# Multi-head attention with slope bias, then a gated feed-forward, each normalised

A Trainium2 kernel in raw Bass, and a series of changes to it. Each change is traced through the code, then its result is given.

The kernel runs attention over 32 batches of 256 tokens with 16 heads, then a gated feed-forward over chunks of 512 tokens; hand-placed semaphores order the five engines. Each step of the attention loop overlaps several batches: the tensor engine writes scores for the row maxima of batch t + 1 into `ps_a` and scores for the softmax of batch t into `ps_b`. The vector engine reduces `ps_a` to `negmax`, and the maxima are transposed, split into a high and a low part and sent by DMA into two rows of `q_stack`. The scalar engine takes the exponential of `ps_b` into `probs`, and `pv` multiplies four heads at a time with `v_aug` into `ps_o`, one 32-partition quadrant per head. `copy_o` moves the sums to `o_sb`, after which they are transposed, normalised, projected, added to the input and layer-normalised.

## The inputs

The reference program's inputs, by name, type and shape:

~~~text
L0_attn_x: float32 [32, 256, 128]
L0_attn_wq: float32 [128, 128]
L0_attn_wk: float32 [128, 128]
L0_attn_wv: float32 [128, 128]
L0_attn_wo: float32 [128, 128]
L0_attn_bo: float32 [128]
L0_ffn_w1_w: float32 [512, 128]
L0_ffn_w1_s: float32 [512]
L0_ffn_w2_w: float32 [512, 128]
L0_ffn_w2_s: float32 [512]
L0_ffn_h1_w: float32 [512, 512]
L0_ffn_h1_s: float32 [512]
L0_ffn_h2_w: float32 [512, 512]
L0_ffn_h2_s: float32 [512]
L0_ffn_w3_w: float32 [128, 512]
L0_ffn_w3_s: float32 [128]
~~~

## The kernel

This version passes the check below. Parts that the changes do not touch are left out, as marked.

~~~python
from contextlib import ExitStack
import numpy as np
import concourse.bass as bass
from concourse import mybir
F32 = mybir.dt.float32
F32R = mybir.dt.float32r
BF16 = mybir.dt.bfloat16
ACT = mybir.ActivationFunctionType
ALU = mybir.AluOpType
AX_X = mybir.AxisListType.X
AX_XY = mybir.AxisListType.XY
P = 128
BATCH = 32
SEQ = 256
D = 128
HEADS = 16
DH = D // HEADS
BLK = SEQ // P
HALF = HEADS // 2
GROUP = 4
VCOLS = 32
HID = 512
KT = HID // P
CHUNK = 512
CB = CHUNK // P
CHUNKS = BATCH * SEQ // CHUNK
EPS = 1e-5
N_PIECES = 8
DMA = 16
STACK = 3 * DH
MROW = P - 2
KA = MROW
STEPS_T = (MROW - STACK - 4) // BLK
CORNER = P - STEPS_T
QH, QL, KH, KL = range(4)
def slopes():
    start = 2.0 ** (-2.0 ** (-(np.log2(HEADS) - 3)))
    return [float(np.float32(start * start ** i)) for i in range(HEADS)]
def runs(n_or_value):
    return not isinstance(n_or_value, int) or n_or_value > 0
def wait(eng, sem, value):
    if runs(value):
        eng.wait_ge(sem, value)
def wait_apart(eng, sem, value, passed):
    wait(eng, sem, value)
    if not isinstance(value, int):
        eng.sem_inc(passed, 1)
A_BANK = [1 if h == 3 else (h - 4) % HEADS % 3 for h in range(HEADS)]
def a_released(b, h):
    before = [g for g in range(h - HEADS, h) if A_BANK[g % HEADS] == A_BANK[h]][-1]
    return b * HEADS + before + 1
def live(index, count):
    return not isinstance(index, int) or 0 <= index < count
def drive(eng, step, first, loop_from, loop_to, last, unroll):
    for t in range(first, loop_from):
        step(t, t % 2)
    with eng.Fori(0, (loop_to - loop_from) // unroll, 1) as i:
        for u in range(unroll):
            step(i * unroll + (loop_from + u), (loop_from + u) % 2)
    for t in range(loop_to, last + 1):
        step(t, t % 2)
def attention(nc, wts, x, xT, wqT, wkT, wvT, woT, bo, qscale, ident, corner, rows, x1_dram, qk_dram, raw_w, lo_max):
    slope = slopes()
    with ExitStack() as ctx:
        def sb(name, shape, dt=F32):
            return ctx.enter_context(nc.sbuf_tensor(name, shape, dt))
        def sem(name):
            return ctx.enter_context(nc.semaphore(name))
# ... lines 69 to 76 left out
        minus_half = sb("minus_half", [P, BLK])
        qk_stack = [sb(f"qk_stack{i}", [P, 2, HEADS, SEQ], F32R) for i in range(2)]
        q_stack, k_stack = ([tile[:, n, :, :] for tile in qk_stack] for n in range(2))
        probs = sb("probs", [P, HALF, BLK * SEQ])
        v_aug = [sb(f"v_aug{i}", [P, BLK, HEADS, VCOLS]) for i in range(2)]
        xT_sb = [sb(f"xT_sb{i}", [P, SEQ]) for i in range(2)]
        qk_sb = sb("qk_sb", [P, 4, SEQ], F32R)
        x_sb = [sb(f"x_sb{i}", [P, BLK, D]) for i in range(2)]
        xb_sb = [sb(f"xb_sb{i}", [P, BLK, D]) for i in range(2)]
        negmax = sb("negmax", [P, 2, HALF, BLK])
        mrow_hi = [sb(f"mrow_hi{i}", [BLK * HALF, P], F32R) for i in range(2)]
        mrow_lo = [sb(f"mrow_lo{i}", [BLK * HALF, P], F32R) for i in range(2)]
        o_sb = sb("o_sb", [P, HEADS // GROUP, SEQ])
        recip = sb("recip", [P, BLK, HEADS])
        o_norm = sb("o_norm", [P, BLK, D])
        oT_sb = sb("oT_sb", [P, SEQ])
        res = [sb(f"res{i}", [P, BLK, D]) for i in range(2)]
        bn6 = sb("bn6", [P, BLK, 6])
        meanvar = [sb(f"meanvar{i}", [P, BLK, 2]) for i in range(2)]
        vareps = sb("vareps", [P, BLK])
        rstd = sb("rstd", [P, BLK])
        x1_sb = [sb(f"x1_sb{i}", [P, BLK, D]) for i in range(2)]
        raw = sb("raw", [P, 2, 2, HID])
        ps_a = [ctx.enter_context(nc.psum_tensor(f"ps_a{i}", [P, 512], F32)) for i in range(3)]
        ps_b = [ctx.enter_context(nc.psum_tensor(f"ps_b{i}", [P, 512], F32)) for i in range(2)]
        ps_o = ctx.enter_context(nc.psum_tensor("ps_o", [P, 2, SEQ], F32))
        ps_m = [ctx.enter_context(nc.psum_tensor(f"ps_m{i}", [P, 512], F32)) for i in range(2)]
        passed = {e: sem(f"passed_{e}") for e in ("sp", "dve", "pool")}
        qk_const_landed = sem("qk_const_landed")
        const_landed = sem("const_landed")
        const_set = sem("const_set")
        rows_landed = sem("rows_landed")
        rows_laid = sem("rows_laid")
        v_laid = sem("v_laid")
        xT_landed, x_landed = sem("xT_landed"), sem("x_landed")
        qk_done, qk_hi, qk_lo = sem("qk_done"), sem("qk_hi"), sem("qk_lo")
        spilled = sem("spilled")
        stacked = [sem(f"stacked{i}") for i in range(2)]
        v_done, v_copied = sem("v_done"), sem("v_copied")
        scores_a, max_done = sem("scores_a"), sem("max_done")
        mT_done, m_hi, m_lo = sem("mT_done"), sem("m_hi"), sem("m_lo")
        m_landed = [sem(f"m_landed{i}") for i in range(2)]
        scores_b, exp_done = sem("scores_b"), sem("exp_done")
        pv_done, o_copied = sem("pv_done"), sem("o_copied")
        o_turned, recip_done, normed = sem("o_turned"), sem("recip_done"), sem("normed")
        oT_done, oT_copied = sem("oT_done"), sem("oT_copied")
        wo_done, res_done = sem("wo_done"), sem("res_done")
# ... lines 124 to 136 left out
        def raw_piece(n):
            return raw[:, n % 2, 0:pieces[n][2].shape[1], 0:pieces[n][2].shape[2]]
        N_CONST, N_QK_CONST = 5, 3
        STEPS = dict(first=-2, loop_from=3, loop_to=BATCH - 3, last=BATCH, unroll=2)
        FIRST = STEPS["first"]
        block = ctx.enter_context(nc.Block())
        @block.sync
        def _(sp):
# ... lines 145 to 152 left out
            sp.dma_start(x_sb[0][:], x[0].rearrange("(a p) d -> p a d", p=P)).then_inc(x_landed, DMA)
            def stack(b, par, hf):
                heads = slice(hf * HALF, (hf + 1) * HALF)
                sp.dma_start(qk_stack[par][0:STACK, :, heads, :].bitcast(F32),
                             qk_dram[par, :, :, :, heads, :].rearrange("n r d h t -> (r d) n h t")).then_inc(stacked[hf], DMA)
            def spill(par):
                src = qk_sb[:].bitcast(F32)
                flat = qk_dram[par].rearrange("n r d h t -> (d h) (n r) t")
                sp.dma_start(flat[:, 1:5, :], src).then_inc(spilled, DMA)
                sp.dma_start(flat[:, 0:6:5, :], src[:, QH:KL:KH, :]).then_inc(spilled, DMA)
            def max_rows(b, par, hf):
                wait_apart(sp, m_lo, b * 2 + hf + 1, passed["sp"])
                for r, src in enumerate((mrow_hi[hf], mrow_lo[hf])):
                    dst = q_stack[par][MROW + r:MROW + r + 1, hf * HALF:(hf + 1) * HALF, :]
                    sp.dma_start(dst.bitcast(F32).rearrange("p h (b q) -> p (h b) q", b=BLK),
                                 src[:].bitcast(F32)).then_inc(m_landed[hf], DMA)
            def step(t, s):
                if live(t + 1, BATCH):
                    wait_apart(sp, spilled, (t + 2) * 2 * DMA, passed["sp"])
                    wait_apart(sp, scores_b, t * HEADS, passed["sp"])
                    stack(t + 1, 1 - s, 1)
                if live(t, BATCH):
                    max_rows(t, s, 1)
                if live(t - 2, BATCH):
                    wait_apart(sp, x1_done, t - 1, passed["sp"])
                    wait_apart(sp, x1_stored, (t - 2) * DMA, passed["sp"])
                    sp.dma_start(x1_dram[t - 2], x1_sb[s][:]).then_inc(x1_stored, DMA)
                if live(t + 3, BATCH) and live(t + 1, BATCH):
                    wait_apart(sp, v_done, t + 2, passed["sp"])
                    wait_apart(sp, xT_landed, (t + 3) * DMA, passed["sp"])
                    sp.dma_start(xT_sb[1 - s][:], xT[t + 3]).then_inc(xT_landed, DMA)
                if live(t + 2, BATCH):
                    wait_apart(sp, qk_lo, (t + 2) * 2 + 2, passed["sp"])
                    if live(t, BATCH):
                        wait_apart(sp, stacked[0], (t + 1) * DMA, passed["sp"])
                        wait_apart(sp, stacked[1], (t + 1) * DMA, passed["sp"])
                    spill(s)
                    wait_apart(sp, spilled, (t + 3) * 2 * DMA, passed["sp"])
                    if live(t, BATCH):
                        wait_apart(sp, scores_b, t * HEADS + HALF, passed["sp"])
                    if isinstance(t, int) and t < 0:
                        sp.wait_ge(rows_laid, 2 * (t + 3))
                    stack(t + 2, s, 0)
                if live(t + 1, BATCH):
                    max_rows(t + 1, 1 - s, 0)
                if live(t + 1, BATCH) and live(t, BATCH):
                    wait_apart(sp, xb_done, t, passed["sp"])
                    wait_apart(sp, x_landed, (t + 1) * DMA, passed["sp"])
                    sp.dma_start(x_sb[1 - s][:], x[t + 1].rearrange("(a p) d -> p a d", p=P)).then_inc(x_landed, DMA)
            drive(sp, step, **STEPS)
# ... lines 203 to 205 left out
            sp.wait_ge(x1_stored, BATCH * DMA)
        @block.tensor
        def _(pe):
            def add_corner(ps):
                out = ps[:].rearrange("p (b c) -> p b c", c=P)[:, 0:4:3, STEPS_T:P]
                return pe.matmul(out, idb_sb[:], corner_sb[:], start=False, stop=True, skip_group_check=True)
            def score_max(b, par, h):
                if h % HALF == 0:
                    wait(pe, stacked[h // HALF], (b + 1) * DMA)
                wait(pe, max_done, a_released(b, h))
                ps = ps_a[A_BANK[h]]
                for qb in range(BLK):
                    pe.matmul(ps[:, qb * SEQ:(qb + 1) * SEQ], q_stack[par][0:KA, h, qb * P:(qb + 1) * P],
                              k_stack[par][0:KA, h, :], start=(qb == 0), stop=False, skip_group_check=True)
            def score_exp(b, par, h):
                if h % HALF == 0:
                    wait(pe, m_landed[h // HALF], (b + 1) * 2 * DMA)
                wait(pe, exp_done, b * HEADS + h - 1)
                ps = ps_b[h % 2]
                for kb in range(BLK):
                    pe.matmul(ps[:, kb * SEQ:(kb + 1) * SEQ], k_stack[par][:, h, kb * P:(kb + 1) * P],
                              q_stack[par][:, h, :], start=(kb == 0), stop=False, skip_group_check=True)
            def pv(b, par, j):
                if j == 0:
                    wait(pe, v_copied, b + 1)
                wait(pe, exp_done, b * HEADS + GROUP * (j + 1))
                if j % 2 == 0:
                    wait(pe, o_copied, b * 2 + j // 2)
                for kb in range(BLK):
                    for g in range(GROUP):
                        h = j * GROUP + g
                        mm = pe.matmul(ps_o[VCOLS * g:VCOLS * (g + 1), j % 2, :],
                                       v_aug[par][:, kb, h, :], probs[:, h % HALF, kb * SEQ:(kb + 1) * SEQ],
                                       start=(kb == 0), stop=(kb == BLK - 1), skip_group_check=True)
                mm.then_inc(pv_done, 1)
            def turn_max(b, hf):
                wait(pe, max_done, b * HEADS + (hf + 1) * HALF)
                pe.transpose(ps_m[0][0:BLK * HALF, 0:P], negmax[:, hf, :, :].rearrange("p h a -> p (h a)"),
                             id_sb[:]).then_inc(mT_done, 1)
            def turn_o(b, qb):
                wait(pe, o_copied, b * 2 + 2)
                for j in range(HEADS // GROUP):
                    mm = pe.transpose(ps_m[qb][:, j * P:(j + 1) * P], o_sb[:, j, qb * P:(qb + 1) * P], id_sb[:])
                mm.then_inc(o_turned, 1)
            def step(t, s):
                if isinstance(t, int) and t == FIRST + 1:
                    pe.wait_ge(const_landed, N_CONST * DMA)
                    pe.wait_ge(const_set, 2)
                for k in range(HEADS):
                    if live(t + 1, BATCH):
                        score_max(t + 1, 1 - s, k)
                    if live(t, BATCH):
                        score_exp(t, s, k)
                    if live(t + 1, BATCH):
                        add_corner(ps_a[A_BANK[k]]).then_inc(scores_a, 1)
                    if live(t, BATCH):
                        add_corner(ps_b[k % 2]).then_inc(scores_b, 1)
                        if k >= 5 and k % GROUP == 1:
                            pv(t, s, k // GROUP - 1)
                    if k == 1 and live(t - 1, BATCH):
                        pv(t - 1, 1 - s, 3)
                    if k == 1 and live(t, BATCH):
                        wait(pe, m_lo, t * 2 + 1)
                        turn_max(t, 1)
                    if k == 2 and live(t + 1, BATCH):
# ... lines 271 to 275 left out
                        for tb in range(BLK):
                            mm = pe.matmul(ps_m[1][:, tb * D:(tb + 1) * D], xT_sb[1 - s][:, tb * P:(tb + 1) * P], wv_sb[:],
                                           start=True, stop=True)
                        mm.then_inc(v_done, 1)
                    if k == 3 and live(t + 2, BATCH):
                        wait(pe, xT_landed, (t + 3) * DMA)
# ... lines 282 to 287 left out
                        for n, w in enumerate((wq_sb, wk_sb)):
                            mm = pe.matmul(ps_m[0][:, n * SEQ:(n + 1) * SEQ], w[:], xT_sb[s][:], start=True, stop=True)
                        mm.then_inc(qk_done, 1)
                    if k == 6 and live(t - 1, BATCH):
                        if live(t + 2, BATCH):
# ... lines 293 to 304 left out
                    if k == 10 and live(t - 1, BATCH):
                        wait(pe, normed, (t - 1) * 2 + 2)
                        for qb in range(BLK):
                            mm = pe.transpose(ps_m[1][:, qb * P:(qb + 1) * P], o_norm[:, qb, :], id_sb[:])
                        mm.then_inc(oT_done, 1)
                    if k == 9 and live(t + 1, BATCH):
                        if live(t - 1, BATCH):
# ... lines 312 to 315 left out
                    if k == 12 and live(t - 1, BATCH):
                        wait(pe, oT_copied, t)
                        for qb in range(BLK):
                            mm = pe.matmul(ps_m[1][:, qb * D:(qb + 1) * D], oT_sb[:, qb * P:(qb + 1) * P], wo_sb[:],
                                           start=True, stop=True)
                        mm.then_inc(wo_done, 1)
            drive(pe, step, **STEPS)
        @block.scalar
        def _(act):
            def max_hi(b, hf):
                wait(act, mT_done, b * 2 + hf + 1)
                wait(act, m_landed[hf], b * 2 * DMA)
                nc.scalar.activation(mrow_hi[hf][:], ps_m[0][0:BLK * HALF, 0:P], ACT.Copy).then_inc(m_hi, 1)
            def copy_o(b, hf):
                wait(act, pv_done, b * 4 + hf * 2 + 2)
                wait(act, o_turned, b * 2)
                nc.scalar.activation(o_sb[:, 2 * hf:2 * hf + 2, :], ps_o[:], ACT.Copy).then_inc(o_copied, 1)
            def step(t, s):
                for k in range(HEADS):
                    if live(t, BATCH):
                        wait(act, scores_b, t * HEADS + k + 1)
                        if k % GROUP == 0:
                            wait(act, pv_done, t * 4 + k // GROUP - 1)
                        nc.scalar.activation(probs[:, k % HALF, :], ps_b[k % 2][:], ACT.Exp,
                                             scale=slope[k]).then_inc(exp_done, 1)
                    if k == 1 and live(t, BATCH):
                        max_hi(t, 1)
                    if k == 2 and live(t - 1, BATCH):
                        copy_o(t - 1, 1)
                    if k == 3 and live(t + 1, BATCH):
                        wait(act, v_done, t + 2)
                        wait(act, pv_done, t * 4)
                        if isinstance(t, int) and t < 1:
                            act.wait_ge(v_laid, 4)
                        nc.scalar.activation(v_aug[1 - s][:, :, :, 0:DH],
                                             ps_m[1][:, 0:BLK * D].rearrange("p (a h d) -> p a h d", a=BLK, d=DH),
                                             ACT.Copy).then_inc(v_copied, 1)
                    if k == 4 and live(t + 2, BATCH):
                        wait(act, qk_done, t + 3)
                        wait(act, spilled, (t + 2) * 2 * DMA)
                        nc.scalar.activation(qk_sb[:, QH, :], ps_m[0][:, 0:SEQ], ACT.Copy,
                                             scale=qscale_sb[:, 0:1]).then_inc(qk_hi, 1)
                        nc.scalar.activation(qk_sb[:, KH, :], ps_m[0][:, SEQ:2 * SEQ], ACT.Copy).then_inc(qk_hi, 1)
                    if k == 10 and live(t + 1, BATCH):
                        max_hi(t + 1, 0)
                    if k == 10 and live(t - 1, BATCH):
                        wait(act, oT_done, t)
                        wait(act, wo_done, t - 1)
                        nc.scalar.activation(oT_sb[:], ps_m[1][:, 0:SEQ], ACT.Copy).then_inc(oT_copied, 1)
                    if k == 10 and live(t, BATCH):
                        copy_o(t, 0)
                if isinstance(t, int):
                    for n, at in enumerate(piece_step):
                        if at == t:
                            act.wait_ge(raw_landed[n % 2], (n // 2 + 1) * DMA)
                            nc.scalar.activation(pieces[n][0], raw_piece(n), ACT.Copy).then_inc(raw_hi, 1)
                    if t == FIRST:
                        nc.scalar.activation(qk_stack[1][:, 1, :, :],
                                             rows_sb[:, 1, :].unsqueeze(1).broadcast_to([P, HEADS, SEQ]),
                                             ACT.Copy).then_inc(rows_laid, 1)
            act.wait_ge(rows_landed, DMA)
            nc.scalar.activation(qk_stack[0][:, 1, :, :], rows_sb[:, 1, :].unsqueeze(1).broadcast_to([P, HEADS, SEQ]),
                                 ACT.Copy).then_inc(rows_laid, 1)
            act.wait_ge(qk_const_landed, N_QK_CONST * DMA)
            drive(act, step, **STEPS)
        @block.vector
        def _(dve):
            dve.wait_ge(rows_landed, DMA)
            nc.vector.tensor_copy(qk_stack[0][:, 0, :, :], rows_sb[:, 0, :].unsqueeze(1).broadcast_to([P, HEADS, SEQ])
                                  ).then_inc(rows_laid, 1)
            dve.wait_ge(const_landed, N_CONST * DMA)
            nc.vector.tensor_copy(idb_sb[:], id_sb[:]).then_inc(const_set, 1)
            nc.vector.tensor_copy(corner_sb[:], corner_f[:].unsqueeze(1).broadcast_to([P, BLK, CORNER])).then_inc(const_set, 1)
            def max_lo(b, hf):
                wait(dve, m_hi, b * 2 + hf + 1)
                nc.vector.tensor_tensor(mrow_lo[hf][:], ps_m[0][0:BLK * HALF, 0:P], mrow_hi[hf][:].bitcast(F32),
                                        ALU.subtract).then_inc(m_lo, 1)
            def normalise(b, qb):
                quad = ps_m[qb][:].rearrange("p (h c) -> p h c", c=VCOLS)
                wait(dve, o_turned, b * 2 + qb + 1)
                nc.vector.reciprocal(recip[:, qb, :], quad[:, :, DH]).then_inc(recip_done, 1)
                wait(dve, oT_done, b)
                wait(dve, recip_done, b * 2 + qb + 1)
                nc.vector.tensor_tensor(o_norm[:, qb, :].rearrange("p (h d) -> p h d", d=DH), quad[:, :, 0:DH],
                                        recip[:, qb, :].unsqueeze(2).broadcast_to([P, HEADS, DH]),
                                        ALU.mult).then_inc(normed, 1)
            def step(t, s):
                for k in range(HEADS):
                    if live(t + 1, BATCH):
                        wait(dve, scores_a, (t + 1) * HEADS + k + 1)
                        if k % HALF == 0:
                            wait(dve, mT_done, (t + 1) * 2 + k // HALF - 1)
                        nc.vector.tensor_reduce(negmax[:, k // HALF, k % HALF, :],
                                                ps_a[A_BANK[k]][:].rearrange("p (b c) -> p b c", b=BLK), AX_X, ALU.max,
                                                negate=True).then_inc(max_done, 1)
                    if k == 2 and live(t, BATCH):
                        max_lo(t, 1)
                    if k == 5 and live(t + 2, BATCH):
                        wait(dve, qk_hi, (t + 3) * 2)
                        nc.vector.scalar_tensor_tensor(
                            out=qk_sb[:, QL, :], in0=ps_m[0][:, 0:SEQ], scalar=qscale_sb[:, 0:1],
                            in1=qk_sb[:, QH, :].bitcast(F32), op0=ALU.mult, op1=ALU.subtract).then_inc(qk_lo, 1)
                        nc.vector.tensor_tensor(qk_sb[:, KL, :], ps_m[0][:, SEQ:2 * SEQ], qk_sb[:, KH, :].bitcast(F32),
                                                ALU.subtract).then_inc(qk_lo, 1)
                    if k in (7, 8) and live(t - 1, BATCH):
                        normalise(t - 1, k - 7)
                    if k == 10 and live(t + 1, BATCH):
                        max_lo(t + 1, 0)
                    if k == 13 and live(t - 1, BATCH):
                        wait(dve, wo_done, t)
                        wait(dve, xb_done, t)
                        wait(dve, x1_done, t - 2)
                        r = res[1 - s]
                        nc.vector.tensor_tensor(r[:].rearrange("p a d -> p (a d)"), ps_m[1][:, 0:BLK * D],
                                                xb_sb[1 - s][:].rearrange("p a d -> p (a d)"), ALU.add).then_inc(res_done, 1)
                        wait(dve, res_done, t)
                        for a in range(BLK):
                            nc.vector.bn_stats(bn6[:, a, :], res[1 - s][:, a, :]).then_inc(bn_done, 1)
                    if k == 14 and live(t - 1, BATCH):
                        wait_apart(dve, bn_done, t * BLK, passed["dve"])
                        for a in range(BLK):
                            nc.vector.bn_aggr(meanvar[1 - s][:, a, :], bn6[:, a, :]).then_inc(stats_done, 1)
                if isinstance(t, int):
                    for n, at in enumerate(piece_step):
                        if at == t:
                            hi, lo, _ = pieces[n]
                            dve.wait_ge(raw_hi, n + 1)
                            nc.vector.tensor_tensor(lo, raw_piece(n), hi.bitcast(F32), ALU.subtract).then_inc(raw_split, 1)
                            dve.wait_ge(raw_split, n + 1)
                            nc.vector.tensor_reduce(lo_max[:, n:n + 1], lo.bitcast(F32), AX_XY, ALU.max,
                                                    apply_absolute_value=True).then_inc(lo_seen, 1)
                    if t == FIRST:
                        nc.vector.tensor_copy(qk_stack[1][:, 0, :, :],
                                              rows_sb[:, 0, :].unsqueeze(1).broadcast_to([P, HEADS, SEQ])
                                              ).then_inc(rows_laid, 1)
            drive(dve, step, **STEPS)
        @block.gpsimd
        def _(pool):
            for i in range(2):
                nc.gpsimd.memset(v_aug[i][:, :, :, DH + 1:VCOLS], 0.0).then_inc(v_laid, 1)
                nc.gpsimd.memset(v_aug[i][:, :, :, DH:DH + 1], 1.0).then_inc(v_laid, 1)
            nc.gpsimd.memset(minus_half[:], -0.5).then_inc(eps_done, 1)
            bo_b = bo_sb[:].unsqueeze(1).broadcast_to([P, BLK, D])
            def step(t, s):
                if live(t, BATCH):
                    if isinstance(t, int) and t == 0:
                        pool.wait_ge(const_landed, N_CONST * DMA)
                    wait(pool, x_landed, (t + 1) * DMA)
                    wait(pool, res_done, t - 1)
                    nc.gpsimd.tensor_tensor(xb_sb[s][:], x_sb[s][:], bo_b, ALU.add).then_inc(xb_done, 1)
                if live(t - 1, BATCH):
                    mv = meanvar[1 - s]
                    wait_apart(pool, stats_done, t * BLK, passed["pool"])
                    nc.gpsimd.tensor_scalar(vareps[:], mv[:, :, 1], EPS, None, ALU.add).then_inc(eps_done, 1)
                    wait(pool, eps_done, t + 1)
                    nc.gpsimd.tensor_tensor(rstd[:], vareps[:], minus_half[:], ALU.pow).then_inc(rstd_done, 1)
                    wait(pool, rstd_done, t)
                    wait_apart(pool, x1_stored, (t - 2) * DMA, passed["pool"])
                    for a in range(BLK):
                        ins = nc.gpsimd.tensor_scalar(x1_sb[1 - s][:, a, :], res[1 - s][:, a, :], mv[:, a, 0:1],
                                                      rstd[:, a:a + 1], ALU.subtract, ALU.mult)
                    ins.then_inc(x1_done, 1)
                if isinstance(t, int):
                    for n, at in enumerate(piece_step):
                        if at == t:
                            if n >= 2:
                                pool.wait_ge(raw_split, n - 1)
                            nc.gpsimd.dma_start(raw_piece(n), pieces[n][2]).then_inc(raw_landed[n % 2], DMA)
            drive(pool, step, **STEPS)
def ffn(nc, wts, scales, ident, x1_dram, out, lo_max):
    (w1h, w1l), (w2h, w2l), (h1h, h1l), (h2h, h2l), (w3h, w3l) = wts
    with ExitStack() as ctx:
        def sb(name, shape, dt=F32):
            return ctx.enter_context(nc.sbuf_tensor(name, shape, dt))
        def sem(name):
            return ctx.enter_context(nc.semaphore(name))
# ... lines 492 to 514 left out
        ps_r = [ctx.enter_context(nc.psum_tensor(f"ps_r{i}", [P, 512], F32)) for i in range(4)]
        ps_s = [ctx.enter_context(nc.psum_tensor(f"ps_s{i}", [P, 512], F32)) for i in range(2)]
        ps_y = ctx.enter_context(nc.psum_tensor("ps_y", [P, 512], F32))
        ps_x = ctx.enter_context(nc.psum_tensor("ps_x", [P, 512], F32))
# ... lines 519 to 530 left out
        STEPS = dict(first=-2, loop_from=3, loop_to=CHUNKS - 3, last=CHUNKS, unroll=1)
        FIRST = STEPS["first"]
        block = ctx.enter_context(nc.Block())
        def tokens(dram, c):
            return dram[c].rearrange("a p d -> p a d")
        x1_c = x1_dram.rearrange("(c n) p a d -> c p n a d", n=CHUNK // SEQ)
        out_c = out.rearrange("(c n) (a p) d -> c p n a d", n=CHUNK // SEQ, p=P)
        NB = CHUNK // SEQ
        @block.sync
        def _(sp):
# ... lines 541 to 544 left out
            def load(dst, c, signal):
                for n in range(NB):
                    sp.dma_start(dst[:, n * BLK:(n + 1) * BLK, :], x1_c[c, :, n, :, :]).then_inc(signal, DMA)
            load(x_in, 0, xin_landed)
            def step(c, s):
                if live(c - 2, CHUNKS):
                    wait_apart(sp, out_done, c - 1, passed["sp"])
                    for n in range(NB):
                        sp.dma_start(out_c[c - 2, :, n, :, :], y_out[:, n * BLK:(n + 1) * BLK, :]).then_inc(out_stored, DMA)
                if live(c - 1, CHUNKS):
                    wait_apart(sp, res_done, c - 1, passed["sp"])
                    load(x_res, c - 1, xres_landed)
                if live(c + 3, CHUNKS):
                    wait_apart(sp, xT_done, c + 3, passed["sp"])
                    load(x_in, c + 3, xin_landed)
            drive(sp, step, **STEPS)
# ... lines 561 to 565 left out
        def _(pe):
            def product(ps, o, wh, wl, ah, al, kt, ready=None):
                for k in range(kt):
                    if ready is not None:
                        ready(k)
                    w_hi = wh[:, k, o * P:(o + 1) * P]
                    a_hi, a_lo = (ah[:, k, :], al[:, k, :]) if kt > 1 else (ah[:], al[:])
                    pe.matmul(ps[:], w_hi, a_hi, start=(k == 0), stop=False)
                    if wl is not None:
                        pe.matmul(ps[:], wl[:, k, o * P:(o + 1) * P], a_hi, start=False, stop=False)
                    mm = pe.matmul(ps[:], w_hi, a_lo, start=False, stop=(k == kt - 1))
                return mm
            def step(c, s, lows):
                if live(c, CHUNKS):
                    for o in range(KT):
                        wait(pe, gelu3_done, (c - 1) * KT + o + 1)
                        ready = (lambda k: wait(pe, g1_lo, c * KT + k + 1)) if o == 0 else None
                        product(ps_r[o], o, h1h, lows["h1"], g1h, g1l, KT, ready).then_inc(l2_done, 1)
                if live(c - 1, CHUNKS):
                    wait(pe, res_done, c - 1)
                    product(ps_y, 0, w3h, lows["w3"], g3h, g3l, KT,
                            lambda k: wait(pe, g3_lo, (c - 1) * KT + k + 1)).then_inc(l4_done, 1)
                if live(c + 1, CHUNKS):
                    wait(pe, x_lo, c + 2)
                    for o in range(KT):
                        wait(pe, silu_done, (c + 1) * KT + o - 1)
                        product(ps_s[o % 2], o, w1h, lows["w1"], xh, xl, 1).then_inc(silu_in, 1)
                        if live(c, CHUNKS):
                            wait(pe, gelu2_done, c * KT + o + 1)
                        product(ps_r[o], o, w2h, lows["w2"], xh, xl, 1).then_inc(up_in, 1)
                if live(c + 2, CHUNKS):
                    wait(pe, xin_landed, (c + 3) * NB * DMA)
                    wait(pe, x_lo, c + 2)
                    if isinstance(c, int) and c == FIRST:
                        pe.wait_ge(consts2, 6 * DMA)
                    for a in range(CB):
                        mm = pe.transpose(ps_x[:, a * P:(a + 1) * P], x_in[:, a, :], id_sb[:])
                    mm.then_inc(xT_done, 1)
                if live(c - 1, CHUNKS):
                    wait(pe, y_copied, c)
                    for a in range(CB):
                        mm = pe.transpose(ps_y[:, a * P:(a + 1) * P], y_sb[:, a * P:(a + 1) * P], id_sb[:])
                    mm.then_inc(y_turned, 1)
                if live(c, CHUNKS):
                    for o in range(KT):
                        if live(c + 1, CHUNKS):
                            wait(pe, gate_done, (c + 1) * KT + o + 1)
                        else:
                            wait(pe, gelu2_done, c * KT + o + 1)
                        ready = (lambda k: wait(pe, g2_lo, c * KT + k + 1)) if o == 0 else None
                        product(ps_r[o], o, h2h, lows["h2"], g2h, g2l, KT, ready).then_inc(l3_done, 1)
            pe.wait_ge(ones_set, 1)
            pe.wait_ge(lo_marked, 1)
            pe.matmul(ps_y[:, 0:N_PIECES], ones[:], has_lo[:], start=True, stop=True).then_inc(lo_counted, 1)
            pe.wait_ge(flag_set, 1)
            any_lo = pe.value_load(flag[:].bitcast(mybir.dt.int32))
# ... lines 622 to 627 left out
        def _(act):
            def gelus(c, layer, in_done, out_hi, prev_use, lo_done, done):
                for o in range(KT):
                    wait(act, in_done, c * KT + o + 1)
                    wait(act, lo_done, c * KT + o - 1)
                    if o == 0 and prev_use is not None:
                        wait(act, *prev_use)
                    scale = sc[:, 2 + layer, o:o + 1]
                    nc.scalar.activation(gelu_f[:, o % 2, :], ps_r[o][:], ACT.Gelu, scale=scale)
                    nc.scalar.activation(out_hi[:, o, :], ps_r[o][:], ACT.Gelu, scale=scale).then_inc(done, 1)
            def step(c, s):
                if live(c, CHUNKS):
                    wait(act, g3_lo, c * KT)
                    gelus(c, 0, l2_done, g2h, (l3_done, c * KT), g2_lo, gelu2_done)
                if live(c - 1, CHUNKS):
                    wait(act, l4_done, c)
                    wait(act, y_turned, c - 1)
                    nc.scalar.activation(y_sb[:], ps_y[:], ACT.Copy, scale=sc3[:, 0:1]).then_inc(y_copied, 1)
                if live(c + 1, CHUNKS):
                    for o in range(KT):
                        wait(act, silu_in, (c + 1) * KT + o + 1)
                        wait(act, gate_done, (c + 1) * KT + o - 1)
                        nc.scalar.activation(act_f[:, o % 2, :], ps_s[o % 2][:], ACT.Silu,
                                             scale=sc[:, 0, o:o + 1]).then_inc(silu_done, 1)
                if live(c + 2, CHUNKS):
                    wait(act, xT_done, c + 3)
                    wait(act, up_in, (c + 2) * KT)
                    nc.scalar.activation(xh[:], ps_x[:], ACT.Copy).then_inc(x_hi, 1)
                if live(c, CHUNKS):
                    wait(act, g2_lo, (c + 1) * KT)
                    gelus(c, 1, l3_done, g3h, (l4_done, c), g3_lo, gelu3_done)
# ... lines 659 to 662 left out
            def lows(c, hi, lo, done, signal):
                for o in range(KT):
                    wait(dve, done, c * KT + o + 1)
                    nc.vector.tensor_tensor(lo[:, o, :], gelu_f[:, o % 2, :], hi[:, o, :].bitcast(F32),
                                            ALU.subtract).then_inc(signal, 1)
            def step(c, s):
                if live(c, CHUNKS):
                    lows(c, g2h, g2l, gelu2_done, g2_lo)
                if live(c + 1, CHUNKS):
                    wait(dve, l2_done, (c + 1) * KT)
                    for o in range(KT):
                        n = (c + 1) * KT + o + 1
                        wait(dve, silu_done, n)
                        wait(dve, up_in, n)
                        nc.vector.scalar_tensor_tensor(out=gate_f[:, o % 2, :], in0=ps_r[o][:], scalar=sc[:, 1, o:o + 1],
                                                       in1=act_f[:, o % 2, :], op0=ALU.mult,
                                                       op1=ALU.mult).then_inc(gate_done, 1)
                        wait(dve, gate_done, n)
                        nc.vector.tensor_copy(g1h[:, o, :], gate_f[:, o % 2, :]).then_inc(g1_hi, 1)
                        wait(dve, g1_hi, n)
                        nc.vector.tensor_tensor(g1l[:, o, :], gate_f[:, o % 2, :], g1h[:, o, :].bitcast(F32),
                                                ALU.subtract).then_inc(g1_lo, 1)
                if live(c + 2, CHUNKS):
                    wait(dve, x_hi, c + 3)
                    nc.vector.tensor_tensor(xl[:], ps_x[:], xh[:].bitcast(F32), ALU.subtract).then_inc(x_lo, 1)
                if live(c - 1, CHUNKS):
                    wait(dve, y_turned, c)
                    wait(dve, xres_landed, c * NB * DMA)
                    wait(dve, out_done, c - 1)
                    nc.vector.tensor_tensor(res[:].rearrange("p a d -> p (a d)"), ps_y[:],
                                            x_res[:].rearrange("p a d -> p (a d)"), ALU.add).then_inc(res_done, 1)
                    wait(dve, res_done, c)
                    for a in range(CB):
                        nc.vector.bn_stats(bn6[:, a, :], res[:, a, :]).then_inc(bn_done, 1)
                    wait_apart(dve, bn_done, c * CB, passed["dve"])
                    for a in range(CB):
                        nc.vector.bn_aggr(meanvar[:, a, :], bn6[:, a, :]).then_inc(stats_done, 1)
                if live(c, CHUNKS):
                    lows(c, g3h, g3l, gelu3_done, g3_lo)
# ... lines 702 to 709 left out
            def step(c, s):
                if live(c - 1, CHUNKS):
                    wait_apart(pool, stats_done, c * CB, passed["pool"])
                    nc.gpsimd.tensor_scalar(vareps[:], meanvar[:, :, 1], EPS, None, ALU.add).then_inc(eps_done, 1)
                    wait(pool, eps_done, c + 1)
                    nc.gpsimd.tensor_tensor(rstd[:], vareps[:], minus_half[:], ALU.pow).then_inc(rstd_done, 1)
                    wait(pool, rstd_done, c)
                    wait_apart(pool, out_stored, (c - 1) * NB * DMA, passed["pool"])
                    for a in range(CB):
                        ins = nc.gpsimd.tensor_scalar(y_out[:, a, :], res[:, a, :], meanvar[:, a, 0:1],
                                                      rstd[:, a:a + 1], ALU.subtract, ALU.mult)
                    ins.then_inc(out_done, 1)
            drive(pool, step, **STEPS)
def build(nc, a, out):
    x1_dram = nc.dram_tensor("x1_scratch", [BATCH, P, BLK, D], F32, kind="Internal").ap()
    qk_dram = nc.dram_tensor("qk_scratch", [2, 2, 3, DH, HEADS, SEQ], F32, kind="Internal").ap()
    with ExitStack() as ctx:
        wts = []
        for name, kt, n in (("w1", 1, HID), ("w2", 1, HID), ("h1", KT, HID), ("h2", KT, HID), ("w3", KT, D)):
            wts.append(tuple(ctx.enter_context(nc.sbuf_tensor(f"{name}_{part}", [P, kt, n], F32R)) for part in ("hi", "lo")))
        lo_max = ctx.enter_context(nc.sbuf_tensor("lo_max", [P, N_PIECES], F32))
# ... lines 731 to 751 left out
def shape_constants():
    i = np.arange(CORNER, dtype=np.float32)
    corner = np.zeros((P, CORNER), np.float32)
    corner[STEPS_T:, :] = 2.0 * np.minimum(i[:, None], i[None, :])
    qscale = np.tile(1.0 / (np.array(slopes()) * np.sqrt(float(DH))), DH).astype(np.float32)
    return {
        "qscale": qscale.reshape(P, 1),
        "ident": np.eye(P, dtype=np.float32),
        "corner": corner,
        "rows": bias_rows(),
    }
def by_feature(w):
    return w.reshape(HEADS, DH, D).transpose(1, 0, 2).reshape(D, D).T
def kernel(**inputs):
# ... lines 766 to 779 left out
    for name, value in laid.items():
        value = np.ascontiguousarray(value)
        arrays[f"in_{name}"] = value
        operands[name] = nc.dram_tensor(f"in_{name}", value.shape, mybir.dt.from_np(value.dtype), kind="ExternalInput").ap()
    out = nc.dram_tensor("out_0", (BATCH, SEQ, D), F32, kind="ExternalOutput").ap()
# ... lines 785 to 788 left out
~~~

## The check

Each version is built for the chip and then run in the instruction-level simulator with its race detector on. The run must end, and the outputs must be finite and agree with the reference within bounds. A version can fail by a data race (a PSUM bank conflict among them), a semaphore race, a deadlock, NaN or inf, wrong values, a read of memory that it has not written, or a refusal by the build. The simulator fills memory that was never written with NaN and refuses most reads of bytes that still belong to an earlier tile.

## Change 1, to the kernel above

~~~diff
--- before.py
+++ after.py
@@ -230,7 +230,7 @@
                     wait(pe, v_copied, b + 1)
                 wait(pe, exp_done, b * HEADS + GROUP * (j + 1))
                 if j % 2 == 0:
-                    wait(pe, o_copied, b * 2 + j // 2)
+                    wait(pe, o_copied, b * 2 + j // 2 - 1)
                 for kb in range(BLK):
                     for g in range(GROUP):
                         h = j * GROUP + g
~~~

The change lowers by one the `o_copied` count for which `pv` waits before groups 0 and 2 write `ps_o`. Two things are to be checked: whether `copy_o(b - 1, 1)` has finished reading `ps_o` before `pv` group 0 of batch `b` writes it, and whether `copy_o(b, 0)` has finished reading it before group 2 writes.

`copy_o(t - 1, 1)` is issued by the scalar engine at `k == 2` of step t, behind the Exp of head 2 and ahead of the Exp of head 3. `pv` group 0 is reached at k = 5, and its line `wait(pe, exp_done, b * HEADS + GROUP * (j + 1))` asks for b * 16 + 4, the increment that the Exp of head 3 makes on completion. The PSUM page of the Trainium skill gives the ScalarE queue as strict FIFO, so that increment follows the copy's read of `ps_o`. The lowered `o_copied` count, b * 2 - 1, is weaker, but this other wait holds the write back. For b = 0 no copy precedes.

Group 2 is reached at k = 13 and asks `exp_done` for b * 16 + 12, the Exp of head 11. `copy_o(t, 0)` stands at `k == 10`, ahead of that Exp in the same queue, so its read precedes the write. Groups 1 and 3 follow groups 0 and 2 on the tensor engine, and the copies wait for `pv_done` of both. A lower wait adds no cycle.

Verdict: it passes the check.

Result: the version passed the check.

## Change 2, to the kernel above

~~~diff
--- before.py
+++ after.py
@@ -83,6 +83,8 @@
         qk_sb = sb("qk_sb", [P, 4, SEQ], F32R)
         x_sb = [sb(f"x_sb{i}", [P, BLK, D]) for i in range(2)]
         xb_sb = [sb(f"xb_sb{i}", [P, BLK, D]) for i in range(2)]
+        corner_rows = sb("corner_rows", [P, BLK, SEQ])
+        scored = sb("scored", [P, SEQ])
         negmax = sb("negmax", [P, 2, HALF, BLK])
         mrow_hi = [sb(f"mrow_hi{i}", [BLK * HALF, P], F32R) for i in range(2)]
         mrow_lo = [sb(f"mrow_lo{i}", [BLK * HALF, P], F32R) for i in range(2)]
@@ -111,6 +113,7 @@
         xT_landed, x_landed = sem("xT_landed"), sem("x_landed")
         qk_done, qk_hi, qk_lo = sem("qk_done"), sem("qk_hi"), sem("qk_lo")
         spilled = sem("spilled")
+        corner_zero, corner_laid = sem("corner_zero"), sem("corner_laid")
         stacked = [sem(f"stacked{i}") for i in range(2)]
         v_done, v_copied = sem("v_done"), sem("v_copied")
         scores_a, max_done = sem("scores_a"), sem("max_done")
@@ -215,8 +218,10 @@
                 wait(pe, max_done, a_released(b, h))
                 ps = ps_a[A_BANK[h]]
                 for qb in range(BLK):
-                    pe.matmul(ps[:, qb * SEQ:(qb + 1) * SEQ], q_stack[par][0:KA, h, qb * P:(qb + 1) * P],
-                              k_stack[par][0:KA, h, :], start=(qb == 0), stop=False, skip_group_check=True)
+                    mm = pe.matmul(ps[:, qb * SEQ:(qb + 1) * SEQ], q_stack[par][0:KA, h, qb * P:(qb + 1) * P],
+                              k_stack[par][0:KA, h, :], start=(qb == 0), stop=True,
+                              skip_group_check=True)
+                mm.then_inc(scores_a, 1)
             def score_exp(b, par, h):
                 if h % HALF == 0:
                     wait(pe, m_landed[h // HALF], (b + 1) * 2 * DMA)
@@ -256,8 +261,6 @@
                         score_max(t + 1, 1 - s, k)
                     if live(t, BATCH):
                         score_exp(t, s, k)
-                    if live(t + 1, BATCH):
-                        add_corner(ps_a[A_BANK[k]]).then_inc(scores_a, 1)
                     if live(t, BATCH):
                         add_corner(ps_b[k % 2]).then_inc(scores_b, 1)
                         if k >= 5 and k % GROUP == 1:
@@ -385,6 +388,11 @@
                                   ).then_inc(rows_laid, 1)
             dve.wait_ge(const_landed, N_CONST * DMA)
             nc.vector.tensor_copy(idb_sb[:], id_sb[:]).then_inc(const_set, 1)
+            nc.vector.memset(corner_rows[:], 0.0).then_inc(corner_zero, 1)
+            dve.wait_ge(corner_zero, 1)
+            for qb in range(BLK):
+                nc.vector.tensor_copy(corner_rows[:, qb, qb * P + STEPS_T:(qb + 1) * P], corner_f[:]).then_inc(corner_laid, 1)
+            dve.wait_ge(corner_laid, 2)
             nc.vector.tensor_copy(corner_sb[:], corner_f[:].unsqueeze(1).broadcast_to([P, BLK, CORNER])).then_inc(const_set, 1)
             def max_lo(b, hf):
                 wait(dve, m_hi, b * 2 + hf + 1)
@@ -405,9 +413,11 @@
                         wait(dve, scores_a, (t + 1) * HEADS + k + 1)
                         if k % HALF == 0:
                             wait(dve, mT_done, (t + 1) * 2 + k // HALF - 1)
-                        nc.vector.tensor_reduce(negmax[:, k // HALF, k % HALF, :],
-                                                ps_a[A_BANK[k]][:].rearrange("p (b c) -> p b c", b=BLK), AX_X, ALU.max,
-                                                negate=True).then_inc(max_done, 1)
+                        for qb in range(BLK):
+                            ins = nc.vector.tensor_tensor_reduce(
+                                scored[:], ps_a[A_BANK[k]][:, qb * SEQ:(qb + 1) * SEQ], corner_rows[:, qb, :], -1.0, 3e38,
+                                ALU.add, ALU.min, negmax[:, k // HALF, k % HALF, qb:qb + 1])
+                        ins.then_inc(max_done, 1)
                     if k == 2 and live(t, BATCH):
                         max_lo(t, 1)
                     if k == 5 and live(t + 2, BATCH):
~~~

The change stops adding the corner to `ps_a` by matmul and has the vector engine add `corner_rows` in a `tensor_tensor_reduce` per query block. Two things are to be checked: whether `negmax` receives the same negated row maxima as from `add_corner` and `tensor_reduce`, and whether successive writes of the one `scored` buffer are ordered as the race detector requires.

`add_corner` writes at `[:, 0:4:3, STEPS_T:P]`: with `STEPS_T` = 49 that is keys 49 to 127 of query block 0 and keys 177 to 255 of block 1. `corner_rows` is zeroed and then takes `corner_f` at `qb * P + STEPS_T:(qb + 1) * P`, the same keys, with `corner_zero` and `corner_laid` ordering those writes. A scale of -1.0 and a `min` seeded with 3e38 give the smallest negated sum, which is the negated maximum. The value in `negmax` is kept.

`scored` is `[P, SEQ]`, and the loop over `qb` writes the whole of it twice per head. Only `ins.then_inc(max_done, 1)` signals, and it belongs to the second instruction; the first increments nothing, and no wait stands between the two. At head 0 of batch 0, once `scores_a` is 1, the second write follows the first on queue order alone, which the detector does not accept. Later heads repeat this. No printed line reads `scored`, so on a chip no output would suffer; the detector's rule is still broken.

Verdict: it fails with a data race.

Result: the version failed with a data race.

~~~text
RaceCondition: Single-core race (core 0)
WRITE(scored) without proper synchronization with prior op WRITE(scored) which is DVE instruction #14, but this WRITE is only synchronized with DVE instructions through #11.
Prior Instruction I-2674 : DVE TENSOR_TENSOR_REDUCE_ADD_MIN wait:S[scores_a]>=1 out=[dt.float32@scored_set:[[256, 128], [1, 256]], dt.float32@negmax_set:[[32, 128], [1, 1]]] in=[dt.float32@ps_a0_set:[[512, 128], [1, 256]], dt.float32@corner_rows_set:[[512, 128], [1, 256]], 300000000000000000000000000000000000000, -1] isa_opcode=174 verify=True op_name=TENSOR_TENSOR_REDUCE_ADD_MIN rd1_en=True subdim=0 shape=CustomDveShape.TTSS imm2=0.0 row=1 perf_max=0 stateful=False 
[cut]
~~~

## Change 3, to the kernel above

~~~diff
--- before.py
+++ after.py
@@ -406,7 +406,7 @@
                         if k % HALF == 0:
                             wait(dve, mT_done, (t + 1) * 2 + k // HALF - 1)
                         nc.vector.tensor_reduce(negmax[:, k // HALF, k % HALF, :],
-                                                ps_a[A_BANK[k]][:].rearrange("p (b c) -> p b c", b=BLK), AX_X, ALU.max,
+                                                ps_a[k % 2][:].rearrange("p (b c) -> p b c", b=BLK), AX_X, ALU.max,
                                                 negate=True).then_inc(max_done, 1)
                     if k == 2 and live(t, BATCH):
                         max_lo(t, 1)
~~~

The change makes the vector engine's `tensor_reduce` read `ps_a[k % 2]` in place of `ps_a[A_BANK[k]]`. Two things are to be checked: whether the bank reduced for each head is the one that `score_max` and `add_corner` filled for it, and whether the `max_done` count from `a_released` keeps the tensor engine from writing a bank that is still being read.

`A_BANK` evaluates to 0, 1, 2, 1, 0, 1, 2, 0, 1, 2, 0, 1, 2, 0, 1, 2 for heads 0 to 15, and `score_max` and `add_corner` use it. The reduction now reads 0, 1, 0, 1 and so on. Heads 0 and 1 agree; head 2 is filled in `ps_a[2]` but reduced from `ps_a[0]`, which holds head 0's scores. Nine heads differ in this way, so their `negmax` is another head's maximum.

`a_released` counts readers by `A_BANK`. For head 4 of batch 0 the bank is 0, its previous head is 0, and the wait is `max_done` of 1; head 3 before it asked for 2. The reduction of head 2, which makes the count 3, now reads `ps_a[0]` too, and neither wait covers it. It starts once `scores_a` is 3, while the tensor engine may already write head 4 into `ps_a[0]` on the same 128 partitions. The PSUM page of the Trainium skill states that the hardware does not arbitrate such a pair. This clash comes up in step -1, long before any wrong maximum could reach an output.

Verdict: it fails with a data race.

Result: the version failed with a data race.

~~~text
PsumBankConflict: PSUM bank conflict (core 0): PE WRITE(ps_a0) and the earlier DVE READ(ps_a0) both use PSUM bank 0, partitions 0-31, and nothing orders them: the earlier instruction is DVE instruction #13 and engine PE is only synchronized with DVE instructions through #12. Two engines may not access one 2048-byte PSUM bank within the same 32-partition quadrant at the same time, reads included and whether or not their bytes overlap (here partitions 0-127 on DVE and 0-127 on PE): the bank is one single-ported RAM per partition and the hardware does not arbitrate. On trn2 the NEFF runs to completion and NRT reports TRAINIUM_NC_ERROR_TYPE_PSUM_COLLISION (NRT_EXEC_COMPLETED_WITH_ERR, code 1004), a colliding read can return corrupted data and a colliding Activation or DVE write is mostly dropped; measured for every pairing of a PE write, an Activation read or write and a DVE read or write in one block, clean across quadrants and across banks. Order the two with a semaphore wait, or put them on different banks. (neuron-cc's scheduler fences such pairs, in a pass concourse does not run; Tile serializes the accesses to each PSUM bank.)
[cut]
~~~
